# A change to a kernel

A Trainium2 kernel in raw Bass for eight cores. Each change is traced through the code before it is run; then its result is given, and at the end why.

## The inputs

From the reference program:

~~~python
kernel_name = 'mk_seq_postln_d1_jaxref_1024_c6b7c8'
~~~

The reference program's inputs, by name, type and shape, before any split over the cores:

~~~text
L0_attn_x: float32 [8, 2048, 1024]
L0_attn_Wq: float32 [1024, 1024]
L0_attn_bq: float32 [1024]
L0_attn_Wk: float32 [1024, 1024]
L0_attn_bk: float32 [1024]
L0_attn_Wv: float32 [1024, 1024]
L0_attn_bv: float32 [1024]
L0_attn_Wo: float32 [1024, 1024]
L0_attn_bo: float32 [1024]
L0_attn_Wrf: float32 [1, 16, 64, 64]
L0_ffn_base_W: float32 [1024, 1024]
L0_ffn_base_b: float32 [1024]
L0_ffn_disc_mu: float32 [8, 1024]
L0_ffn_disc_sigma: float32 [8, 1024]
L0_ffn_down_W: float32 [8, 1024, 64]
L0_ffn_down_b: float32 [8, 64]
L0_ffn_up_W: float32 [8, 64, 1024]
L0_ffn_up_b: float32 [8, 1024]
L0_ffn_conv_W: float32 [8, 1024, 1024]
L0_ffn_conv_b: float32 [8, 1024]
~~~

## The kernel

This version passes the check below. Parts that the changes do not touch are left out, as marked.

~~~python
from contextlib import ExitStack
import numpy as np
import concourse.bass as bass
import concourse.mybir as mybir
from concourse.bass_utils import run_bass_kernel_spmd
F32 = mybir.dt.float32
BF16 = mybir.dt.bfloat16
AF = mybir.ActivationFunctionType
ALU = mybir.AluOpType
AX = mybir.AxisListType
NCORES = 8
L = 2048
D = 1024
C = 8
LT = 16
E = 8
EPS_ATTN = 1e-6
EPS_LN = 1e-5
W3_H = 0
W3_MSEL = 2048
W3_WD = 3072
W3_WU = 3584
W3_CB = 4104
W3_BB = 3072
Y_MSTAT = 3072
Y_MCOLS = 3264
Y_LTERM = 3280
Y_DISC = 3408
Y_MTMP = 3600
S_TOK = 1
S_FT = 10
S_DEN = 11
S_WO = 20
S_ADD = 21
S_RS = 22
S_AP = 23
S_X2T = 24
NSTEP = S_X2T + 31
NST = 10
LAST = [0, 10, 1, 2, 11, 3, 4, 12, 5, 6, 13, 7, 8, 14, 9, 15]
def build_program():
    nc = bass.Bass("TRN2", target_bir_lowering=False)
    def din(name, shape, dt=F32):
        return nc.dram_tensor(name, shape, dt, kind="ExternalInput").ap()
    xT = din("xT", [128, C * L])
    xtok = din("xtok", [L, D])
    xtok_t = xtok.rearrange("(t p) d -> p t d", p=128)
    wq = din("wq", [128, C * D])
    wk = din("wk", [128, C * D])
# ... lines 50 to 54 left out
    wuaug = din("wuaug", [E * 128, C * 65])
    wct = [din(f"wct{i}", [E * 128, 2 * D]) for i in range(4)]
    smalls = din("smalls", [128, 152])
    rows3 = din("rows3", [1, 3 * D])
# ... lines 59 to 66 left out
    out = nc.dram_tensor("out", [L, D], F32, kind="ExternalOutput").ap()
    out_t = out.rearrange("(t p) d -> t p d", p=128)
    with ExitStack() as ctx:
        def sb(name, shape, dt=BF16):
            return ctx.enter_context(nc.sbuf_tensor(name, shape, dt))
        def pst(name):
            return ctx.enter_context(nc.psum_tensor(name, [128, 512], F32))
        xt = sb("xt", [128, 16384])
        xr = sb("xr", [128, 16384])
        ekr = sb("ekr", [128, 16384])
        w1 = sb("w1", [128, 8192])
        w2 = sb("w2", [128, 8192])
        w3 = sb("w3", [128, 8192])
        w4 = sb("w4", [128, 8192])
        yt = sb("yt", [128, 8192])
# ... lines 82 to 88 left out
        onesf_s = sb("onesf_s", [128, 128], F32)
# ... lines 90 to 96 left out
        mxhl = sb("mxhl", [128, 256])
        lsum = sb("lsum", [128, 16], F32)
        pick = sb("pick", [128, 32], F32)
        rowidx = sb("rowidx", [128, 1], mybir.dt.uint32)
        expidx = sb("expidx", [128, 1], mybir.dt.uint32)
        bdcol = sb("bdcol", [64, 1], F32)
        lnst = sb("lnst", [128, 80], F32)
        epscol = sb("epscol", [128, 1], F32)
        acc = gt.bitcast(F32)[:, 0:1024]
        acct = [gt.bitcast(F32)[:, 1024 + i * 128:1152 + i * 128] for i in range(2)]
        zst = [yt.bitcast(F32)[:, i * 1024:(i + 1) * 1024] for i in range(3)]
        mstat = yt.bitcast(F32)[:, Y_MSTAT:Y_MSTAT + 192]
        mcols = yt.bitcast(F32)[:, Y_MCOLS:Y_MCOLS + 16]
        lterm = yt.bitcast(F32)[:, Y_LTERM:Y_LTERM + 128]
        discw = yt.bitcast(F32)[:, Y_DISC:Y_DISC + 192]
        mtmp = yt.bitcast(F32)[:, Y_MTMP:Y_MTMP + 64]
        bb = w3.bitcast(F32)[64:65, W3_BB:W3_BB + 1024]
        zf = [ekr.bitcast(F32)[:, i * 1024:(i + 1) * 1024] for i in range(8)]
        zf += [w2.bitcast(F32)[:, i * 1024:(i + 1) * 1024] for i in range(NST - 8)]
        pb = [pst(f"pb{i}") for i in range(8)]
        pbb = [p.bitcast(BF16) for p in pb]
        def sem(name):
            return ctx.enter_context(nc.semaphore(name))
        d_const = sem("d_const")
        d_w0 = sem("d_w0")
        d_ident = sem("d_ident")
        d_wk = [sem(f"d_wk{i}") for i in range(8)]
        d_x0 = [sem(f"d_x0_{i}") for i in range(4)]
# ... lines 125 to 131 left out
        d_wbase = sem("d_wbase")
        d_bb = sem("d_bb")
        d_wd = sem("d_wd")
# ... lines 135 to 145 left out
        g_mm = sem("g_mm")
# ... lines 147 to 150 left out
        den_mm = sem("den_mm")
        wo_mm = sem("wo_mm")
        x2t_mm = sem("x2t_mm")
        loss_mm = sem("loss_mm")
        m_mm = sem("m_mm")
        base_mm = sem("base_mm")
        h_mm = sem("h_mm")
# ... lines 158 to 162 left out
        q_ev = sem("q_ev")
        eq_ex = sem("eq_ex")
        den_ln = sem("den_ln")
# ... lines 166 to 170 left out
        h_ev = sem("h_ev")
# ... lines 172 to 181 left out
        dblk_ev = sem("dblk_ev")
# ... lines 183 to 185 left out
        mx_rd = sem("mx_rd")
# ... lines 187 to 189 left out
        res_ad = sem("res_ad")
# ... lines 191 to 193 left out
        x2t_ev = sem("x2t_ev")
        mst_bn = sem("mst_bn")
        m_ch = sem("m_ch")
        l_ch = sem("l_ch")
        e_ch = sem("e_ch")
# ... lines 199 to 202 left out
        st_ad = sem("st_ad")
# ... lines 204 to 208 left out
        g_hone = sem("g_hone")
        def kt(i):
            return kring[:, (i % 3) * 512:(i % 3) * 512 + 512]
        def k2(i):
            return kring[:, 1536 + (i % 3) * 512:2048 + (i % 3) * 512]
        def lnd(i):
            return kring.bitcast(F32)[:, (i % 2) * 512:(i % 2) * 512 + 512]
        def rd(i):
            return kring[:, 2048 + (i % 2) * 512:2560 + (i % 2) * 512]
        def shf(ltb):
            return nring[0:32, (ltb % 2) * 512:(ltb % 2) * 512 + 512]
        def qt(i):
            return ekr[:, (i % 12) * 512:(i % 12) * 512 + 512]
        def phi(i):
            return ekr[:, 6144 + (i % 18) * 512:6656 + (i % 18) * 512]
        def dblk(c):
            return ekr[:, 15360 + c * 128:15488 + c * 128]
        def w0(c):
            return w0pb[:, c * 128:c * 128 + 128]
        def x2t(lt, kc):
            b = (lt // 4) * 4096 + kc * 512 + (lt % 4) * 128
            return xt[:, b:b + 128]
        def mxpart(ltb, part):
            m = mxhl[:, (ltb % 2) * 128:(ltb % 2) * 128 + 128]
            return m.rearrange("p (j x) -> p j x", j=4)[:, :, part * 16:part * 16 + 16]
        def ek4(i):
            ltb, c = divmod(i, 8)
            e = ekr[:, ltb * 4096:ltb * 4096 + 4096].rearrange("p (j f) -> p j f", j=4)
            return e[:, :, c * 128:c * 128 + 128]
        def lns(lt):
            return lnst[:, (lt % 4) * 20:(lt % 4) * 20 + 20]
        blk = ctx.enter_context(nc.Block())
        @blk.tensor
        def _(t):
            for i in range(33):
                if i < 32:
# ... lines 245 to 251 left out
                    for kc in range(C):
                        if i == 0 and kc % 2 == 0:
                            t.wait_ge(d_x0[kc // 2], 16)
                        mm = t.matmul(pb[i % 2][:, 0:512],
                                      w1[:, c * 1024 + kc * 128:c * 1024 + kc * 128 + 128],
                                      xt[:, ltb * 4096 + kc * 512:ltb * 4096 + kc * 512 + 512],
                                      start=(kc == 0), stop=(kc == C - 1))
                    mm.then_inc(k_mm, 1)
                if i >= 1:
                    n = i - 1
# ... lines 262 to 266 left out
                    for j in range(4):
# ... lines 268 to 270 left out
                        mm = t.matmul(o, k2(n)[:, j * 128:j * 128 + 128], negmask_s[:],
                                      start=False, stop=True)
                    mm.then_inc(ek_mm, 1)
            t.wait_ge(ek_ex, 32)
            for g in range(16):
# ... lines 276 to 278 left out
                for lt in range(LT):
                    if g == 0 and lt % 4 == 0:
                        t.wait_ge(d_xr[lt // 4], 16)
                    mm = t.matmul(pb[g % 4][:, 0:512],
                                  xr[:, lt * 1024 + kc * 128:lt * 1024 + kc * 128 + 128],
                                  ekr[:, lt * 1024 + half * 512:lt * 1024 + half * 512 + 512],
                                  start=(lt == 0), stop=(lt == LT - 1))
                mm.then_inc(y_mm, 1)
                if g == 1:
                    t.wait_ge(acc_a, 24)
                    t.wait_ge(d_const, 80)
                    for c in range(C):
                        mm = t.matmul(pb[4][:, c:c + 1], acc[:, c * 128:c * 128 + 128],
                                      onesf_s[:, 0:1], start=True, stop=True)
                    mm.then_inc(dcol_mm, 1)
                if g == 3:
                    t.wait_ge(d_ch, 1)
                    t.matmul(pb[5][:, 0:8], blk1_s[:], dcol[:, 0:8], start=True,
                             stop=True).then_inc(z_mm, 1)
                if g == 5:
                    t.wait_ge(d_ch, 5)
# ... lines 300 to 303 left out
                    t.matmul(pb[4][0:1, 128:256], dbf[:, 8:9], identb_s[:], start=True,
                             stop=True).then_inc(drow_mm, 1)
            t.wait_ge(d_wv, 16)
            t.wait_ge(d_wo, 16)
# ... lines 308 to 310 left out
            for s in range(C + 1):
                if s < C:
# ... lines 313 to 318 left out
                    t.matmul(pb[s % 2][:, 0:128], kring[0:1, s * 128:s * 128 + 128],
                             kring[0:1, 2048 + s * 128:2176 + s * 128],
                             start=False, stop=True).then_inc(n_mm, 1)
                if s >= 1:
                    c = s - 1
                    t.wait_ge(nt_ev, c + 1)
                    for half in range(2):
                        if c >= 2:
                            t.wait_ge((g_eva, g_evv)[half], c - 1)
                        o = pb[2 + 2 * (c % 2) + half][:, 0:512]
                        mm = t.matmul(o, nring[:, c * 128:c * 128 + 128],
                                      w4[:, c * 1024 + half * 512:c * 1024 + half * 512 + 512],
                                      start=True, stop=(c > 0))
                        if c == 0:
                            mm = t.matmul(o, dprow[:],
                                          kring[0:1, 1024 + half * 512:1536 + half * 512],
                                          start=False, stop=True)
                        mm.then_inc(g_mm, 1)
            def base(lt, oh, bank, alone):
                for kc in range(C):
                    wb = kc * 1024 + oh * 512
                    mm = t.matmul(bank[:, 0:512], x2t(lt, kc), w1[:, wb:wb + 512],
                                  start=(kc == 0), stop=(alone and kc == C - 1))
                return mm
            def base_aside(lt):
                t.wait_ge(x2t_ev, lt + 1)
                if lt == 0:
                    t.wait_ge(d_wbase, 16)
                    t.wait_ge(q_ev, 32)
                if lt == 1:
                    t.wait_ge(mx_rd, 32)
                    t.wait_ge(eq_ex, 32)
                if lt == 2:
                    t.wait_ge(den_ln, 32)
                    t.wait_ge(res_ad, 32)
                if lt >= 3:
                    t.wait_ge(st_ad, lt - 2)
                base(lt, 0, pb[2 * (lt % 3)], True)
                base(lt, 1, pb[2 * (lt % 3) + 1], True).then_inc(base_mm, 1)
            for g in range(NSTEP):
                n = g
                if n < 32:
                    ltb, c = divmod(n, 8)
                    if n == 0:
                        t.wait_ge(d_wq, 16)
                        t.wait_ge(nt_ev, 8)
                    if n >= 2:
                        t.wait_ge(q_ev, n - 1)
                    for kc in range(C):
                        wb = kc * 1024 + c * 128
                        xb = ltb * 4096 + kc * 512
                        mm = t.matmul(pb[n % 2][:, 0:512], w2[:, wb:wb + 128],
                                      xt[:, xb:xb + 512], start=(kc == 0), stop=(kc == C - 1))
                    mm.then_inc(q_mm, 1)
                n = g - S_DEN
                if 0 <= n < 32:
                    if n == 0:
                        t.wait_ge(dblk_ev, 1)
                    t.wait_ge(eq_ex, n + 1)
                    if n >= 1:
                        t.wait_ge(den_ln, n)
                    t.matmul(pb[4][:, 0:512], dblk(n % 8), phi(n), start=True,
                             stop=True).then_inc(den_mm, 1)
                n = g - S_TOK
                if 0 <= n < 32:
                    t.wait_ge(q_ev, n + 1)
                    if n == 0:
                        t.wait_ge(g_eva, 8)
                        t.wait_ge(g_evv, 8)
                    if n >= 1:
                        t.wait_ge(mx_rd, n)
                    for j in range(4):
                        mm = t.matmul(pb[2][:, j * 128:j * 128 + 128],
                                      qt(n)[:, j * 128:j * 128 + 128], w0(n % 8), start=True,
                                      stop=True)
                    mm.then_inc(s_mm, 1)
                n = g - S_WO
                if 0 <= n < 32:
                    lt, half = divmod(n, 2)
                    if n % 8 == 0:
                        t.wait_ge(phn, n + 8)
                    if n >= 2:
                        t.wait_ge(res_ad, n - 1)
                    for c in range(C):
                        mm = t.matmul(pb[5 + half][:, 0:512],
                                      phi((lt // 4) * 8 + c)[:, (lt % 4) * 128:
                                                             (lt % 4) * 128 + 128],
                                      gt[:, c * 1024 + half * 512:c * 1024 + half * 512 + 512],
                                      start=(c == 0), stop=(c == C - 1))
                    mm.then_inc(wo_mm, 1)
                if g % 8 == 1 and 9 <= g <= 33:
                    ltb = (g - 9) // 8
                    t.wait_ge(mx_lo, ltb + 1)
                    if g > S_X2T:
                        t.wait_ge(x2t_ev, (g - S_X2T - 1) // 2 + 1)
                    for j in range(4):
                        b = (ltb % 2) * 128 + j * 32
                        mm = t.transpose(pbb[7][0:32, j * 128:j * 128 + 128], mxhl[:, b:b + 32],
                                         identb_s[:])
                    mm.then_inc(mxt_mm, 1)
                n = g - S_FT
                if 0 <= n < 32:
                    ltb, c = divmod(n, 8)
                    if n == 0:
                        t.wait_ge(d_ind, 16)
                    if c == 0:
                        t.wait_ge(shf_ev, ltb + 1)
                    if n >= 1:
                        t.wait_ge(eq_ex, n)
                    t.matmul(pb[3][:, 0:512], w0(c), qt(n), start=True, stop=False)
                    t.matmul(pb[3][:, 0:512], w3[0:32, c * 128:c * 128 + 128], shf(ltb),
                             start=False, stop=True).then_inc(st_mm, 1)
                if g >= S_X2T and (g - S_X2T) % 2 == 0:
                    lt = (g - S_X2T) // 2
                    t.wait_ge(x2_ap, lt + 1)
                    if lt >= 1:
                        t.wait_ge(x2t_ev, lt)
                    t.wait_ge(shf_ev, min(4, (g - 1) // 8))
                    for c in range(C):
                        mm = t.transpose(pbb[7][:, c * 128:c * 128 + 128],
                                         xr[:, lt * 1024 + c * 128:lt * 1024 + c * 128 + 128],
                                         identb_s[:])
                    mm.then_inc(x2t_mm, 1)
                if g >= NSTEP - 3:
                    base_aside(g - NSTEP + 3)
            for lt in range(3, NST):
                base_aside(lt)
                if lt == 3:
                    t.wait_ge(l_ch, 4)
                    t.wait_ge(x2t_ev, LT)
                    t.matmul(pb[6][:, 0:8], onesf_s[:], lsum[:, 0:8], start=True,
                             stop=True).then_inc(loss_mm, 1)
                if 6 <= lt <= 9:
                    ltb = lt - 6
                    if ltb == 0:
                        t.wait_ge(d_wd, 16)
                        t.wait_ge(e_ch, 2)
                    if ltb >= 2:
                        t.wait_ge(h_ev, ltb - 1)
                    for kc in range(C):
                        mm = t.matmul(pb[6 + ltb % 2][0:64, 0:512],
                                      w3[:, W3_WD + kc * 64:W3_WD + kc * 64 + 64],
                                      xt[:, ltb * 4096 + kc * 512:ltb * 4096 + kc * 512 + 512],
                                      start=(kc == 0), stop=(kc == C - 1))
                    mm.then_inc(h_mm, 1)
            t.wait_ge(d_wu, 16)
            t.wait_ge(h_ev, 4)
            for kc in range(C):
                if kc % 2 == 0:
                    t.wait_ge(d_wct[kc // 2], 16)
                for oh in range(2):
                    mm = t.matmul(pb[6 + oh][0:65, 0:512],
                                  w3[:, W3_WU + kc * 65:W3_WU + kc * 65 + 65],
                                  w4[:, kc * 1024 + oh * 512:kc * 1024 + oh * 512 + 512],
                                  start=(kc == 0), stop=(kc == C - 1))
            mm.then_inc(m_mm, 1)
            for i, lt in enumerate(LAST):
                if i == 0:
                    t.wait_ge(st_ad, NST)
                if i >= 4:
                    t.wait_ge(o_ap, i - 3)
                for oh in range(2):
                    bank = pb[2 * (i % 4) + oh]
                    if lt >= NST:
                        base(lt, oh, bank, False)
                        t.matmul(bank[:, 0:512], identb_s[:],
                                 xr[:, lt * 1024 + oh * 512:lt * 1024 + oh * 512 + 512],
                                 start=False, stop=False)
                    if i == 0 and oh == 0:
                        t.wait_ge(m_ev, 1)
                        t.wait_ge(mb_ad, 1)
                        t.wait_ge(g_hone, 1)
                    mm = t.matmul(bank[:, 0:512], w3[0:65, W3_H + lt * 128:W3_H + lt * 128 + 128],
                                  w3[0:65, W3_MSEL + oh * 512:W3_MSEL + oh * 512 + 512],
                                  start=(lt < NST), stop=True)
                mm.then_inc(out_mm, 1)
        @blk.scalar
        def _(a):
            a.preload_act_table_set("natural_log_exp_and_others")
            a.wait_ge(d_const, 80)
# ... lines 499 to 516 left out
            for c in range(C):
                a.wait_ge(g_mm, 2 * c + 1)
                a.activation(gt[:, c * 1024:c * 1024 + 512], pb[2 + 2 * (c % 2)][:, 0:512],
                             AF.Identity, bias=0.0, scale=1.0).then_inc(g_eva, 1)
            a.wait_ge(v_eps, 1)
            for g in range(NSTEP):
# ... lines 523 to 532 left out
                if n < 32:
# ... lines 534 to 536 left out
                    a.activation(qt(n), pb[n % 2][:, 0:512], AF.Identity,
                                 bias=smallsb[:, n % 8:n % 8 + 1], scale=1.0).then_inc(q_ev, 1)
                n = g - S_DEN
                if 0 <= n < 32:
                    a.wait_ge(den_mm, n + 1)
                    a.activation(lnd(n), pb[4][:, 0:512], AF.Ln, bias=0.0,
                                 scale=1.0).then_inc(den_ln, 1)
                    a.wait_ge(den_ln, n + 1)
                    if n >= 2:
                        a.wait_ge(phn, n - 1)
# ... lines 547 to 557 left out
                if 0 <= n < 32:
                    a.wait_ge(st_mm, n + 1)
                    if n >= 18:
                        a.wait_ge(wo_mm, (n - 18) // 8 * 8 + 8)
                    a.activation(phi(n), pb[3][:, 0:512], AF.Exp, bias=0.0,
                                 scale=1.0).then_inc(eq_ex, 1)
            a.wait_ge(v_bd, 3)
            for ltb in range(4):
                a.wait_ge(h_mm, ltb + 1)
                a.activation(w3[0:64, W3_H + ltb * 512:W3_H + ltb * 512 + 512],
                             pb[6 + ltb % 2][0:64, 0:512], AF.Relu, bias=bdcol[:],
                             scale=1.0).then_inc(h_ev, 1)
            a.wait_ge(m_mm, 1)
            a.activation(w3[0:64, W3_MSEL:W3_MSEL + 512], pb[6][0:64, 0:512], AF.Identity,
# ... lines 572 to 591 left out
        def _(v):
# ... lines 593 to 633 left out
            for c in range(C):
                x = v.tensor_scalar(dblk(c), blk1_s[:], dcol[:, 16 + c:17 + c], None, ALU.mult)
            x.then_inc(dblk_ev, 1)
            for s in range(C + 1):
                if s < C:
# ... lines 639 to 647 left out
                if s >= 1:
                    c = s - 1
                    v.wait_ge(g_mm, 2 * c + 2)
                    v.tensor_copy(gt[:, c * 1024 + 512:c * 1024 + 1024],
                                  pb[3 + 2 * (c % 2)][:, 0:512]).then_inc(g_evv, 1)
# ... lines 653 to 663 left out
            v.tensor_mul(iv3[:, :, 2, :], mu3, mi3).then_inc(v_disc, 1)
            v.tensor_scalar(iv3[:, :, 1, :], mi3, -2.0 / 1024.0, None, ALU.mult)
            v.wait_ge(v_disc, 4)
            v.tensor_scalar(iv3[:, :, 0, :], iv3[:, :, 0, :], 1.0 / 1024.0, None, ALU.mult)
            v.tensor_reduce(lsum[:, 8:16], iv3[:, :, 2, :].rearrange("p c e -> p e c"), AX.X,
                            ALU.add).then_inc(v_disc, 1)
            v.wait_ge(v_disc, 5)
            v.tensor_scalar(lsum[:, 8:16], lsum[:, 8:16], 1.0 / 1024.0, None,
                            ALU.mult).then_inc(v_disc, 1)
            pending = []
            for g in range(NSTEP):
                lt, odd = divmod(g - S_AP, 2)
                if 0 <= lt < LT and odd == 0:
                    ls = lns(lt)
                    v.wait_ge(rsa, lt + 1)
                    v.scalar_tensor_tensor(ls[:, 16:17], ls[:, 12:13], -1.0, ls[:, 15:16],
                                           ALU.mult, ALU.mult).then_inc(nma, 1)
                n = g - S_ADD
                if 0 <= n < 32:
                    lt, half = divmod(n, 2)
                    z = zst[lt % 3][:, half * 512:half * 512 + 512]
                    ls = lns(lt)
                    v.wait_ge(wo_mm, n + 1)
                    if lt >= 3:
                        v.wait_ge(x2_ap, lt - 2)
                    v.tensor_add(z, pb[5 + half][:, 0:512],
                                 xr[:, lt * 1024 + half * 512:lt * 1024 + half * 512 + 512]
                                 ).then_inc(res_ad, 1)
                    v.wait_ge(res_ad, n + 1)
                    v.bn_stats(ls[:, half * 6:half * 6 + 6], z).then_inc(bna, 1)
                    if half == 1:
                        v.wait_ge(bna, n + 1)
                        v.bn_aggr(ls[:, 12:14], ls[:, 0:12]).then_inc(aga, 1)
                n = g - S_TOK
                if 0 <= n < 32:
# ... lines 699 to 702 left out
                    v.tensor_reduce(m4[:, :, c, :],
                                    pb[2][:].rearrange("p (j h f) -> p j h f", j=4, h=2), AX.X,
                                    ALU.max, negate=True).then_inc(mx_rd, 1)
                    if c == 7:
                        m3 = m.rearrange("p (j x) -> p j x", j=4)
                        v.wait_ge(mx_rd, n + 1)
                        if ltb >= 2:
                            v.wait_ge(mxt_mm, ltb - 1)
# ... lines 711 to 713 left out
                if g % 8 == 1 and 9 <= g <= 33:
                    ltb = (g - 9) // 8
                    v.wait_ge(mxt_mm, ltb + 1)
                    v.tensor_copy(shf(ltb), pbb[7][0:32, 0:512]).then_inc(shf_ev, 1)
                lt, odd = divmod(g - S_X2T, 2)
                if 0 <= lt < LT and odd == 0:
                    v.wait_ge(x2t_mm, lt + 1)
                    v.tensor_copy(
                        xt[:, (lt // 4) * 4096:(lt // 4) * 4096 + 4096].rearrange(
                            "p (c l) -> p c l", c=C)[:, :, (lt % 4) * 128:(lt % 4) * 128 + 128],
                        pbb[7][:].rearrange("p (c l) -> p c l", c=C)).then_inc(x2t_ev, 1)
                    if lt % 4 == 3:
                        pending.extend((c, lt // 4) for c in range(C))
                for c, q in pending[:1] if g < NSTEP - 1 else pending:
                    v.wait_ge(x2t_ev, 4 * q + 4)
                    v.bn_stats(mstat[:, c * 24 + q * 6:c * 24 + q * 6 + 6],
                               xt[:, q * 4096 + c * 512:q * 4096 + c * 512 + 512]
                               ).then_inc(mst_bn, 1)
                del pending[:1 if g < NSTEP - 1 else 8]
            v.wait_ge(mst_bn, 32)
            for c in range(C):
                x = v.bn_aggr(mcols[:, c * 2:c * 2 + 2], mstat[:, c * 24:c * 24 + 24])
            x.then_inc(m_ch, 1)
            m3 = mcols.rearrange("p (c k) -> p c k", c=C)
            v.wait_ge(m_ch, 1)
            v.tensor_mul(mtmp[:, 0:8], m3[:, :, 0], m3[:, :, 0]).then_inc(m_ch, 1)
            v.wait_ge(m_ch, 2)
            v.tensor_add(m3[:, :, 1], m3[:, :, 1], mtmp[:, 0:8]).then_inc(m_ch, 1)
            def put_aside(lt):
                b0 = pb[2 * (lt % 3)]
                b1 = pb[2 * (lt % 3) + 1]
                v.wait_ge(base_mm, lt + 1)
                v.tensor_add(zf[lt][:, 0:512], b0[:, 0:512], xr[:, lt * 1024:lt * 1024 + 512])
                v.tensor_add(zf[lt][:, 512:1024], b1[:, 0:512],
                             xr[:, lt * 1024 + 512:lt * 1024 + 1024]).then_inc(st_ad, 1)
            lt4 = lterm.rearrange("p (k c e) -> p k c e", k=2, c=C)
            v.wait_ge(m_ch, 3)
            v.tensor_mul(lt4[:, 0], iv3[:, :, 0, :], m3[:, :, 1:2].to_broadcast([128, C, 8]))
            v.tensor_mul(lt4[:, 1], iv3[:, :, 1, :],
                         m3[:, :, 0:1].to_broadcast([128, C, 8])).then_inc(l_ch, 2)
            v.wait_ge(l_ch, 2)
            v.tensor_reduce(lsum[:, 0:8], lterm.rearrange("p (k e) -> p e k", e=8), AX.X,
                            ALU.add).then_inc(l_ch, 1)
            v.wait_ge(l_ch, 3)
            v.tensor_add(lsum[:, 0:8], lsum[:, 0:8], lsum[:, 8:16]).then_inc(l_ch, 1)
            put_aside(0)
            v.wait_ge(loss_mm, 1)
            v.tensor_reduce(pick[:, 0:1], pb[6][:, 0:8], AX.X, ALU.min).then_inc(e_ch, 1)
            v.wait_ge(e_ch, 1)
            v.tensor_scalar(pick[:, 8:16], pb[6][:, 0:8], pick[:, 0:1], None,
                            ALU.is_equal).then_inc(e_ch, 1)
            v.wait_ge(e_ch, 2)
            v.scalar_tensor_tensor(pick[:, 16:24], pick[:, 8:16], -8.0, eidx_s[:], ALU.mult,
                                   ALU.add).then_inc(e_ch, 1)
            v.wait_ge(e_ch, 3)
            v.tensor_reduce(pick[:, 24:25], pick[:, 16:24], AX.X, ALU.min).then_inc(e_ch, 1)
            v.wait_ge(e_ch, 4)
            v.tensor_scalar(rowidx[:], pick[:, 24:25], 128.0, pidx_s[:], ALU.mult, ALU.add)
            v.tensor_copy(expidx[:], pick[:, 24:25]).then_inc(v_idx, 1)
            v.tensor_scalar(pick[0:64, 0:8], pick[0:64, 16:24], pick[0:64, 24:25], None,
                            ALU.is_equal).then_inc(v_bd, 1)
            v.wait_ge(v_bd, 1)
            v.tensor_mul(pick[0:64, 8:16], smallsb[0:64, 144:152],
                         pick[0:64, 0:8]).then_inc(v_bd, 1)
            v.wait_ge(v_bd, 2)
            v.tensor_reduce(bdcol[:], pick[0:64, 8:16], AX.X, ALU.add).then_inc(v_bd, 1)
            for lt in range(1, NST):
                put_aside(lt)
            v.wait_ge(d_cb, 16)
            v.wait_ge(d_bb, 16)
            v.tensor_add(bb, bb, w3[64:65, W3_CB:W3_CB + 1024]).then_inc(v_cb, 1)
            v.wait_ge(m_mm, 1)
            v.wait_ge(v_cb, 1)
            v.tensor_add(w3[64:65, W3_MSEL:W3_MSEL + 512], pb[6][64:65, 0:512],
                         bb[:, 0:512])
            v.tensor_add(w3[64:65, W3_MSEL + 512:W3_MSEL + 1024], pb[7][64:65, 0:512],
                         bb[:, 512:1024]).then_inc(mb_ad, 1)
            z_done = 0
            for i, lt in enumerate(LAST):
                ls = lns(i)
                b0 = pb[2 * (i % 4)]
                b1 = pb[2 * (i % 4) + 1]
                v.wait_ge(out_mm, i + 1)
                if lt < NST:
                    v.tensor_add(b0[:, 0:512], b0[:, 0:512], zf[lt][:, 0:512])
                    v.tensor_add(b1[:, 0:512], b1[:, 0:512], zf[lt][:, 512:1024]).then_inc(z_ad, 1)
                    z_done += 1
                    v.wait_ge(z_ad, z_done)
                if i >= 4:
                    v.wait_ge(o_ap, i - 3)
                v.bn_stats(ls[:, 0:6], b0[:, 0:512])
                v.bn_stats(ls[:, 6:12], b1[:, 0:512]).then_inc(bnb, 1)
                v.wait_ge(bnb, i + 1)
                v.bn_aggr(ls[:, 12:14], ls[:, 0:12]).then_inc(agb, 1)
                v.wait_ge(rsb, i + 1)
                v.scalar_tensor_tensor(ls[:, 16:17], ls[:, 12:13], -1.0, ls[:, 15:16],
                                       ALU.mult, ALU.mult).then_inc(nmb, 1)
        @blk.sync
        def _(sp):
            for dst, ext in ((smallsb, smalls), (onesf_s, onesf), (blk1_s, blk1),
                             (pidx_s, pidx), (eidx_s, eidx)):
                sp.dma_start(dst[:], ext).then_inc(d_const, 16)
            sp.wait_ge(n_mm, 8)
            sp.dma_start(bb, rows3[0:1, 2048:3072]).then_inc(d_bb, 16)
            for i, lt in enumerate(LAST):
                sp.wait_ge(o_ap, i + 1)
                sp.dma_start(out_t[lt], zst[i % 3]).then_inc(d_out[i % 3], 16)
            sp.wait_ge(d_out[0], 16 * 6)
            sp.wait_ge(d_out[1], 16 * 5)
            sp.wait_ge(d_out[2], 16 * 5)
        @blk.gpsimd
        def _(g):
# ... lines 826 to 838 left out
            for i in range(4):
                g.dma_start(xr[:, i * 4096:(i + 1) * 4096].rearrange("p (t d) -> p t d", t=4),
                            xtok_t[:, i * 4:(i + 1) * 4, :]).then_inc(d_xr[i], 16)
            g.dma_start(w3[:], wv).then_inc(d_wv, 16)
            g.dma_start(w4[:], wo).then_inc(d_wo, 16)
            g.dma_start(w2[:], wq).then_inc(d_wq, 16)
            g.wait_ge(ek_mm, 32)
            g.dma_start(kring[0:1, 0:2048], rows3[0:1, 0:2048]).then_inc(d_rows, 16)
            g.dma_start(w1[:], wbase).then_inc(d_wbase, 16)
            g.wait_ge(n_mm, 8)
            g.dma_start(w3[0:32, 0:1024], indhl).then_inc(d_ind, 16)
            g.memset(w3[64:65, W3_H:W3_H + 2048], 1.0).then_inc(g_hone, 1)
            g.wait_ge(g_hone, 1)
            for n in range(32):
                g.wait_ge(rden, n + 1)
                g.tensor_mul(phi(n), phi(n), rd(n)).then_inc(phn, 1)
            by_row = bass.IndirectOffsetOnAxis(ap=rowidx[:, 0:1], axis=0)
            g.wait_ge(g_mm, 16)
            g.wait_ge(v_idx, 1)
            g.indirect_dma_start(w3[:, W3_WD:W3_WD + 512], None, downw, by_row
                                 ).then_inc(d_wd, 16)
            g.indirect_dma_start(w3[:, W3_WU:W3_WU + 520], None, wuaug, by_row
                                 ).then_inc(d_wu, 16)
            for i in range(4):
                g.indirect_dma_start(w4[:, i * 2048:(i + 1) * 2048], None, wct[i],
                                     by_row).then_inc(d_wct[i], 16)
            g.indirect_dma_start(w3[:, W3_CB:W3_CB + 1024], None, convb,
                                 bass.IndirectOffsetOnAxis(ap=expidx[:, 0:1], axis=0)
                                 ).then_inc(d_cb, 16)
    return nc
def _chunkT(wT):
    m = wT.shape[1]
    return np.ascontiguousarray(
        wT.reshape(8, 128, m).transpose(1, 0, 2).reshape(128, 8 * m))
def prep_inputs(inp):
# ... lines 874 to 905 left out
    wct = (convW.transpose(0, 2, 1).reshape(8, 8, 128, 1024)
           .transpose(0, 2, 1, 3).reshape(1024, 8192))
# ... lines 908 to 933 left out
    shared["eidx"] = np.tile(np.arange(8, 16, dtype=f32), (128, 1))
    b1 = np.zeros((128, 128), f32)
# ... lines 936 to 951 left out
    return in_maps
def kernel(**inputs):
    in_maps = prep_inputs(inputs)
    nc = build_program()
    res = run_bass_kernel_spmd(nc, in_maps, core_ids=list(range(NCORES)))
    return np.stack([np.asarray(r["out"], np.float32) for r in res.results], axis=0)
~~~

## The check

Each version is built for the chip and then run in the instruction-level simulator with its race detector on. The run must end, and the outputs must be finite and agree with the reference within bounds. A version can fail by a data race, a semaphore race, a deadlock, NaN or inf, wrong values, a read of memory that it has not written, or a refusal by the build. The simulator fills memory that was never written with NaN and refuses most reads of bytes that still belong to an earlier tile. The race detector takes semaphore waits and drains, with what follows from them, as order. Queue order serves between TensorE's matmuls and transposes, except in the row-tile case below; on another engine it does not order a compute instruction's write after an earlier compute instruction's read, whatever the distance. It also counts as data races, when nothing orders them, two engines on one PSUM bank and 32-partition quadrant, reads included; two matmuls from different row tiles of one tiling mode into one bank and quadrant; and two Pool instructions in which different Q7 cores both read or both write the same 16 partitions, the cores being counted from each operand's start partition. A wait on an engine's compute instruction covers its earlier compute instructions. Most reads of SBUF or PSUM bytes last written under another tensor's name are refused, padding included.

## Change 1, to the kernel above

~~~diff
--- before.py
+++ after.py
@@ -23,10 +23,10 @@
 W3_CB = 4104
 W3_BB = 3072
 Y_MSTAT = 3072
-Y_MCOLS = 3264
-Y_LTERM = 3280
-Y_DISC = 3408
-Y_MTMP = 3600
+Y_MCOLS = 3312
+Y_LTERM = 3328
+Y_DISC = 3456
+Y_MTMP = 3648
 S_TOK = 1
 S_FT = 10
 S_DEN = 11
@@ -36,8 +36,11 @@
 S_AP = 23
 S_X2T = 24
 NSTEP = S_X2T + 31
-NST = 10
-LAST = [0, 10, 1, 2, 11, 3, 4, 12, 5, 6, 13, 7, 8, 14, 9, 15]
+NST = 9
+HELD = (9, 11, 10)
+LAST = [9, 11, 10, 0, 1, 12, 2, 3, 13, 4, 5, 14, 6, 7, 15, 8]
+PART = (3, 7, 11, 14, 15)
+BSTEP = [32, 34, 36, 38, 40, 42, 44, 46, 48, 50, 52, 53]
 def build_program():
     nc = bass.Bass("TRN2", target_bir_lowering=False)
     def din(name, shape, dt=F32):
@@ -105,14 +108,16 @@
         acc = gt.bitcast(F32)[:, 0:1024]
         acct = [gt.bitcast(F32)[:, 1024 + i * 128:1152 + i * 128] for i in range(2)]
         zst = [yt.bitcast(F32)[:, i * 1024:(i + 1) * 1024] for i in range(3)]
-        mstat = yt.bitcast(F32)[:, Y_MSTAT:Y_MSTAT + 192]
+        mstat = yt.bitcast(F32)[:, Y_MSTAT:Y_MSTAT + 240]
         mcols = yt.bitcast(F32)[:, Y_MCOLS:Y_MCOLS + 16]
         lterm = yt.bitcast(F32)[:, Y_LTERM:Y_LTERM + 128]
         discw = yt.bitcast(F32)[:, Y_DISC:Y_DISC + 192]
         mtmp = yt.bitcast(F32)[:, Y_MTMP:Y_MTMP + 64]
         bb = w3.bitcast(F32)[64:65, W3_BB:W3_BB + 1024]
-        zf = [ekr.bitcast(F32)[:, i * 1024:(i + 1) * 1024] for i in range(8)]
-        zf += [w2.bitcast(F32)[:, i * 1024:(i + 1) * 1024] for i in range(NST - 8)]
+        zf = [w2.bitcast(F32)[:, i * 1024:(i + 1) * 1024] for i in range(4)]
+        zf += [w4.bitcast(F32)[:, i * 1024:(i + 1) * 1024] for i in range(4)]
+        zf += [ekr.bitcast(F32)[:, i * 1024:(i + 1) * 1024] for i in range(NST - 8)]
+        wc = ekr[:, 8192:16384]
         pb = [pst(f"pb{i}") for i in range(8)]
         pbb = [p.bitcast(BF16) for p in pb]
         def sem(name):
@@ -340,21 +345,9 @@
                     mm = t.matmul(bank[:, 0:512], x2t(lt, kc), w1[:, wb:wb + 512],
                                   start=(kc == 0), stop=(alone and kc == C - 1))
                 return mm
-            def base_aside(lt):
+            def base_aside(lt, oh, bank):
                 t.wait_ge(x2t_ev, lt + 1)
-                if lt == 0:
-                    t.wait_ge(d_wbase, 16)
-                    t.wait_ge(q_ev, 32)
-                if lt == 1:
-                    t.wait_ge(mx_rd, 32)
-                    t.wait_ge(eq_ex, 32)
-                if lt == 2:
-                    t.wait_ge(den_ln, 32)
-                    t.wait_ge(res_ad, 32)
-                if lt >= 3:
-                    t.wait_ge(st_ad, lt - 2)
-                base(lt, 0, pb[2 * (lt % 3)], True)
-                base(lt, 1, pb[2 * (lt % 3) + 1], True).then_inc(base_mm, 1)
+                base(lt, oh, bank, True).then_inc(base_mm, 1)
             for g in range(NSTEP):
                 n = g
                 if n < 32:
@@ -370,15 +363,6 @@
                         mm = t.matmul(pb[n % 2][:, 0:512], w2[:, wb:wb + 128],
                                       xt[:, xb:xb + 512], start=(kc == 0), stop=(kc == C - 1))
                     mm.then_inc(q_mm, 1)
-                n = g - S_DEN
-                if 0 <= n < 32:
-                    if n == 0:
-                        t.wait_ge(dblk_ev, 1)
-                    t.wait_ge(eq_ex, n + 1)
-                    if n >= 1:
-                        t.wait_ge(den_ln, n)
-                    t.matmul(pb[4][:, 0:512], dblk(n % 8), phi(n), start=True,
-                             stop=True).then_inc(den_mm, 1)
                 n = g - S_TOK
                 if 0 <= n < 32:
                     t.wait_ge(q_ev, n + 1)
@@ -406,6 +390,14 @@
                                       gt[:, c * 1024 + half * 512:c * 1024 + half * 512 + 512],
                                       start=(c == 0), stop=(c == C - 1))
                     mm.then_inc(wo_mm, 1)
+                if g in BSTEP:
+                    i = BSTEP.index(g)
+                    if i == 0:
+                        t.wait_ge(d_wbase, 16)
+                        t.wait_ge(q_ev, 32)
+                    if i >= 2:
+                        t.wait_ge(st_ad, i - 1)
+                    base_aside(i // 2, i % 2, pb[i % 2])
                 if g % 8 == 1 and 9 <= g <= 33:
                     ltb = (g - 9) // 8
                     t.wait_ge(mx_lo, ltb + 1)
@@ -416,6 +408,15 @@
                         mm = t.transpose(pbb[7][0:32, j * 128:j * 128 + 128], mxhl[:, b:b + 32],
                                          identb_s[:])
                     mm.then_inc(mxt_mm, 1)
+                n = g - S_DEN
+                if 0 <= n < 32:
+                    if n == 0:
+                        t.wait_ge(dblk_ev, 1)
+                    t.wait_ge(eq_ex, n + 1)
+                    if n >= 1:
+                        t.wait_ge(den_ln, n)
+                    t.matmul(pb[4][:, 0:512], dblk(n % 8), phi(n), start=True,
+                             stop=True).then_inc(den_mm, 1)
                 n = g - S_FT
                 if 0 <= n < 32:
                     ltb, c = divmod(n, 8)
@@ -439,28 +440,36 @@
                                          xr[:, lt * 1024 + c * 128:lt * 1024 + c * 128 + 128],
                                          identb_s[:])
                     mm.then_inc(x2t_mm, 1)
-                if g >= NSTEP - 3:
-                    base_aside(g - NSTEP + 3)
-            for lt in range(3, NST):
-                base_aside(lt)
-                if lt == 3:
-                    t.wait_ge(l_ch, 4)
-                    t.wait_ge(x2t_ev, LT)
-                    t.matmul(pb[6][:, 0:8], onesf_s[:], lsum[:, 0:8], start=True,
-                             stop=True).then_inc(loss_mm, 1)
-                if 6 <= lt <= 9:
-                    ltb = lt - 6
-                    if ltb == 0:
-                        t.wait_ge(d_wd, 16)
-                        t.wait_ge(e_ch, 2)
-                    if ltb >= 2:
-                        t.wait_ge(h_ev, ltb - 1)
-                    for kc in range(C):
-                        mm = t.matmul(pb[6 + ltb % 2][0:64, 0:512],
-                                      w3[:, W3_WD + kc * 64:W3_WD + kc * 64 + 64],
-                                      xt[:, ltb * 4096 + kc * 512:ltb * 4096 + kc * 512 + 512],
-                                      start=(kc == 0), stop=(kc == C - 1))
-                    mm.then_inc(h_mm, 1)
+            t.wait_ge(mx_rd, 32)
+            t.wait_ge(eq_ex, 32)
+            base_aside(6, 0, pb[2])
+            base_aside(6, 1, pb[3])
+            t.wait_ge(den_ln, 32)
+            base_aside(7, 0, pb[4])
+            t.wait_ge(res_ad, 32)
+            t.wait_ge(l_ch, 4)
+            t.matmul(pb[6][:, 0:8], onesf_s[:], lsum[:, 0:8], start=True,
+                     stop=True).then_inc(loss_mm, 1)
+            base_aside(7, 1, pb[5])
+            t.wait_ge(st_ad, 14)
+            base_aside(8, 0, pb[2])
+            base_aside(8, 1, pb[3])
+            t.wait_ge(d_wd, 16)
+            t.wait_ge(e_ch, 2)
+            t.wait_ge(x2t_ev, 16)
+            for ltb in range(4):
+                if ltb >= 2:
+                    t.wait_ge(h_ev, ltb - 1)
+                for kc in range(C):
+                    mm = t.matmul(pb[6 + ltb % 2][0:64, 0:512],
+                                  w3[:, W3_WD + kc * 64:W3_WD + kc * 64 + 64],
+                                  xt[:, ltb * 4096 + kc * 512:ltb * 4096 + kc * 512 + 512],
+                                  start=(kc == 0), stop=(kc == C - 1))
+                mm.then_inc(h_mm, 1)
+            for i, n_st in ((0, 12), (2, 16), (1, 18)):
+                t.wait_ge(st_ad, n_st)
+                for oh in range(2):
+                    base(HELD[i], oh, pb[2 * i + oh], False)
             t.wait_ge(d_wu, 16)
             t.wait_ge(h_ev, 4)
             for kc in range(C):
@@ -469,18 +478,17 @@
                 for oh in range(2):
                     mm = t.matmul(pb[6 + oh][0:65, 0:512],
                                   w3[:, W3_WU + kc * 65:W3_WU + kc * 65 + 65],
-                                  w4[:, kc * 1024 + oh * 512:kc * 1024 + oh * 512 + 512],
+                                  wc[:, kc * 1024 + oh * 512:kc * 1024 + oh * 512 + 512],
                                   start=(kc == 0), stop=(kc == C - 1))
             mm.then_inc(m_mm, 1)
             for i, lt in enumerate(LAST):
-                if i == 0:
-                    t.wait_ge(st_ad, NST)
                 if i >= 4:
                     t.wait_ge(o_ap, i - 3)
                 for oh in range(2):
                     bank = pb[2 * (i % 4) + oh]
                     if lt >= NST:
-                        base(lt, oh, bank, False)
+                        if lt not in HELD:
+                            base(lt, oh, bank, False)
                         t.matmul(bank[:, 0:512], identb_s[:],
                                  xr[:, lt * 1024 + oh * 512:lt * 1024 + oh * 512 + 512],
                                  start=False, stop=False)
@@ -670,6 +678,12 @@
             v.wait_ge(v_disc, 5)
             v.tensor_scalar(lsum[:, 8:16], lsum[:, 8:16], 1.0 / 1024.0, None,
                             ALU.mult).then_inc(v_disc, 1)
+            def half_aside(i, b):
+                lt, oh = divmod(i, 2)
+                v.wait_ge(base_mm, i + 1)
+                v.tensor_add(zf[lt][:, oh * 512:oh * 512 + 512], pb[b][:, 0:512],
+                             xr[:, lt * 1024 + oh * 512:lt * 1024 + oh * 512 + 512]
+                             ).then_inc(st_ad, 1)
             pending = []
             for g in range(NSTEP):
                 lt, odd = divmod(g - S_AP, 2)
@@ -722,30 +736,27 @@
                         xt[:, (lt // 4) * 4096:(lt // 4) * 4096 + 4096].rearrange(
                             "p (c l) -> p c l", c=C)[:, :, (lt % 4) * 128:(lt % 4) * 128 + 128],
                         pbb[7][:].rearrange("p (c l) -> p c l", c=C)).then_inc(x2t_ev, 1)
-                    if lt % 4 == 3:
-                        pending.extend((c, lt // 4) for c in range(C))
-                for c, q in pending[:1] if g < NSTEP - 1 else pending:
-                    v.wait_ge(x2t_ev, 4 * q + 4)
-                    v.bn_stats(mstat[:, c * 24 + q * 6:c * 24 + q * 6 + 6],
-                               xt[:, q * 4096 + c * 512:q * 4096 + c * 512 + 512]
-                               ).then_inc(mst_bn, 1)
-                del pending[:1 if g < NSTEP - 1 else 8]
-            v.wait_ge(mst_bn, 32)
+                    if lt in PART:
+                        pending.extend((c, PART.index(lt)) for c in range(C))
+                n = 8 if g == NSTEP - 1 else 4 if g >= NSTEP - 3 else 1
+                for c, q in pending[:n]:
+                    lo = PART[q - 1] + 1 if q else 0
+                    b = (lo // 4) * 4096 + c * 512 + (lo % 4) * 128
+                    v.wait_ge(x2t_ev, PART[q] + 1)
+                    v.bn_stats(mstat[:, c * 30 + q * 6:c * 30 + q * 6 + 6],
+                               xt[:, b:b + (PART[q] + 1 - lo) * 128]).then_inc(mst_bn, 1)
+                del pending[:n]
+                if g - 1 in BSTEP:
+                    half_aside(BSTEP.index(g - 1), BSTEP.index(g - 1) % 2)
+            v.wait_ge(mst_bn, 40)
             for c in range(C):
-                x = v.bn_aggr(mcols[:, c * 2:c * 2 + 2], mstat[:, c * 24:c * 24 + 24])
+                x = v.bn_aggr(mcols[:, c * 2:c * 2 + 2], mstat[:, c * 30:c * 30 + 30])
             x.then_inc(m_ch, 1)
             m3 = mcols.rearrange("p (c k) -> p c k", c=C)
             v.wait_ge(m_ch, 1)
             v.tensor_mul(mtmp[:, 0:8], m3[:, :, 0], m3[:, :, 0]).then_inc(m_ch, 1)
             v.wait_ge(m_ch, 2)
             v.tensor_add(m3[:, :, 1], m3[:, :, 1], mtmp[:, 0:8]).then_inc(m_ch, 1)
-            def put_aside(lt):
-                b0 = pb[2 * (lt % 3)]
-                b1 = pb[2 * (lt % 3) + 1]
-                v.wait_ge(base_mm, lt + 1)
-                v.tensor_add(zf[lt][:, 0:512], b0[:, 0:512], xr[:, lt * 1024:lt * 1024 + 512])
-                v.tensor_add(zf[lt][:, 512:1024], b1[:, 0:512],
-                             xr[:, lt * 1024 + 512:lt * 1024 + 1024]).then_inc(st_ad, 1)
             lt4 = lterm.rearrange("p (k c e) -> p k c e", k=2, c=C)
             v.wait_ge(m_ch, 3)
             v.tensor_mul(lt4[:, 0], iv3[:, :, 0, :], m3[:, :, 1:2].to_broadcast([128, C, 8]))
@@ -756,7 +767,8 @@
                             ALU.add).then_inc(l_ch, 1)
             v.wait_ge(l_ch, 3)
             v.tensor_add(lsum[:, 0:8], lsum[:, 0:8], lsum[:, 8:16]).then_inc(l_ch, 1)
-            put_aside(0)
+            half_aside(12, 2)
+            half_aside(13, 3)
             v.wait_ge(loss_mm, 1)
             v.tensor_reduce(pick[:, 0:1], pb[6][:, 0:8], AX.X, ALU.min).then_inc(e_ch, 1)
             v.wait_ge(e_ch, 1)
@@ -777,8 +789,8 @@
                          pick[0:64, 0:8]).then_inc(v_bd, 1)
             v.wait_ge(v_bd, 2)
             v.tensor_reduce(bdcol[:], pick[0:64, 8:16], AX.X, ALU.add).then_inc(v_bd, 1)
-            for lt in range(1, NST):
-                put_aside(lt)
+            for i, b in ((14, 4), (15, 5), (16, 2), (17, 3)):
+                half_aside(i, b)
             v.wait_ge(d_cb, 16)
             v.wait_ge(d_bb, 16)
             v.tensor_add(bb, bb, w3[64:65, W3_CB:W3_CB + 1024]).then_inc(v_cb, 1)
@@ -853,14 +865,14 @@
                 g.wait_ge(rden, n + 1)
                 g.tensor_mul(phi(n), phi(n), rd(n)).then_inc(phn, 1)
             by_row = bass.IndirectOffsetOnAxis(ap=rowidx[:, 0:1], axis=0)
-            g.wait_ge(g_mm, 16)
+            g.wait_ge(wo_mm, 32)
             g.wait_ge(v_idx, 1)
             g.indirect_dma_start(w3[:, W3_WD:W3_WD + 512], None, downw, by_row
                                  ).then_inc(d_wd, 16)
             g.indirect_dma_start(w3[:, W3_WU:W3_WU + 520], None, wuaug, by_row
                                  ).then_inc(d_wu, 16)
             for i in range(4):
-                g.indirect_dma_start(w4[:, i * 2048:(i + 1) * 2048], None, wct[i],
+                g.indirect_dma_start(wc[:, i * 2048:(i + 1) * 2048], None, wct[i],
                                      by_row).then_inc(d_wct[i], 16)
             g.indirect_dma_start(w3[:, W3_CB:W3_CB + 1024], None, convb,
                                  bass.IndirectOffsetOnAxis(ap=expidx[:, 0:1], axis=0)
~~~

### Trace

1. The diff, in order.
- Constants: `mstat` grows to 240 floats; mcols, lterm, discw and mtmp shift up by 48 inside `yt`. `NST = 9`; HELD, LAST, PART and BSTEP are new or changed.
- `zf` moves to `w2` (0-3), `w4` (4-7) and `ekr` (8); `wc = ekr[:, 8192:16384]`.
- PE: `base_aside` now does one half and increments `base_mm` per half. The den matmul moves below Wo, base and the mxt transposes.
- PE: a BSTEP block on pb0/pb1, then a straight tail on pb2-pb7, HELD bases, and M reading `wc`.
- DVE: `half_aside` with `st_ad` per half, five-part `bn_stats`, and `v.wait_ge(mst_bn, 40)`.
- Pool: waits `wo_mm` 32 instead of `g_mm` 16, and gathers wct into `wc`.

2. Layout of `yt`. mstat is 3072..3312, mcols ..3328, lterm ..3456, discw ..3648, mtmp ..3712. `yt` has 8192 bf16, which is 4096 floats. The regions touch without overlap, and zst ends at 3072. Per chunk, `c * 30 + q * 6 + 6` peaks at 7*30+24+6 = 240. The layout is sound.

3. `zf` in `w2`. Do the q projections still read `w2` when zf[0] is written? The last q matmul is at g=31. The first base is at g=32, and `v.wait_ge(base_mm, i + 1)` precedes the write. Matmuls complete in program order, so that increment covers q. zf[4..7] lie in `w4`, last read by the g matmuls before the step loop; the same wait covers them. Closed by that wait.

4. `wc` over phi and dblk. phi occupies 6144..15360 of `ekr`, dblk 15360..16384, so `wc` overlaps both. Wo's last read is at g = 20+31 = 51; den's last, which reads dblk, is at g = 42. `g.wait_ge(wo_mm, 32)` follows both in PE order. Pool's own phi products reach PE through `phn`, which Wo waited for (`t.wait_ge(phn, n + 8)`). zf[8] is bf16 columns 0..2048, below `wc`. Closed.

5. BSTEP on PE and DVE. i=0 at g=32 uses pb0, after `q_ev` 32. i=2 at g=36 waits `st_ad` 1, from half_aside(0), which DVE issues at g=33. i=6 at g=44 waits 5, from half_aside(4) at DVE g=41. i=11 at g=53 waits 10, from half_aside(9) at g=51; half_aside(11) falls at g=54. All twelve have a DVE partner. Tile 5 needs `x2t_ev` 6, and that tile's transpose is at g=34. No cycle and no unevacuated bank.

6. Moved den matmul. Could Wo now wait for a den behind it? Wo n=0 at g=20 needs `phn` 8; dens 0..7 run at g=11..18. Wo n=24 at g=44 needs `phn` 32; den 31 runs at g=42. ACT's exp n=18, in step 28, needs `wo_mm` 8, given by Wo 7 at g=27; n=26, in step 36, needs 16, given at g=35. Closed. Part of ACT's step body is left out, but its numbering is unchanged.

7. The five-part statistics, counted. `NSTEP = 24 + 31 = 55`, so g runs to 54. A tile lt is transposed at g = 24 + 2*lt, and eight entries are appended when `lt in PART`:
- lt=3 at g=30, lt=7 at g=38, lt=11 at g=46, lt=14 at g=52, lt=15 at g=54. Total 40 entries.
The number taken is `n = 8 if g == NSTEP - 1 else 4 if g >= NSTEP - 3 else 1`: 1 up to g=51, 4 at g=52 and 53, 8 at g=54.

8. Draining by hand.
- g=30..37: eight entries, one per step; pending ends at 0, `mst_bn` at 8.
- g=38..45: the same; `mst_bn` 16, pending 0.
- g=46..51: eight appended at 46, six taken; pending 2, `mst_bn` 22.
- g=52: eight appended, pending 10, four taken; pending 6, `mst_bn` 26.
- g=53: nothing appended (odd step); four taken; pending 2, `mst_bn` 30.
- g=54: eight appended, pending 10; n=8, so eight taken; pending 2, `mst_bn` 38.
The loop ends with (6, 4) and (7, 4) still in `pending`.

9. Does anything drain those two, or increment `mst_bn` otherwise? The old code took the entire list at the last step (`if g < NSTEP - 1 else pending`); the new one caps it at 8. After the loop comes `v.wait_ge(mst_bn, 40)` directly. The only printed `.then_inc(mst_bn, 1)` is the loop's. In the old version four groups gave 4*8 = 32, matching `v.wait_ge(mst_bn, 32)`, so no left-out increment was needed for that count. `n` is assigned just before the slice and not altered between. The semaphore stops at 38.

10. Consequence. DVE sits at `mst_bn` >= 40 with no other engine able to raise it. `m_ch` and `l_ch` stay at 0 on that path. PE runs base 6 into pb2/pb3 and base 7 half 0 into pb4, then stops at `t.wait_ge(l_ch, 4)`. Pool waits for `v_idx`, which DVE never issues; sync waits for `o_ap`. The run cannot end.

11. Could something fail before that? Up to g=54 the new accesses are the base matmuls, half_aside and the new `bn_stats` slices. lo=12 gives b = 12288 + c*512 with 384 columns; lo=15 gives b = 12288 + c*512 + 384 with 128 columns. Both stay inside one chunk, and `v.wait_ge(x2t_ev, PART[q] + 1)` orders them after the copies. half_aside reads `xr` after `base_mm`, whose base waited for `x2t_ev`, itself behind `x2_ap`. In the tail, pb2 and pb3 are taken after `mx_rd` 32 and `eq_ex` 32, pb4 after `den_ln` 32. The den and phi reads on PE precede these in order. No race appears before the stall.

12. Places past the stall, briefly. PE's `st_ad` 14 before base 8 matches half_aside(12) and (13) on pb2/pb3. HELD waits 12, 16, 18 match the evacuations of pb0/pb1, pb4/pb5 and pb2/pb3. `HELD = (9, 11, 10)` equals the first three of LAST. These look consistent but are not reached to the end.

13. Forecast. The sure fault, on every schedule, is the count: 38 increments against a wait for 40. It leaves DVE stopped and the others behind it. No earlier memory fault was found, so the run should end as a hang.

Verdict before the run: it deadlocks (chance of passing: 2 in 100).

### Result

The version deadlocked.

~~~text
DeadlockException: Deadlock detected!
simulate(): machine quiescent with 5 timeline(s) still parked — deadlock:
  Core 0: DVE is stuck at I-4186 (EventSemaphore, just before kernel.py:753): mst_bn (Sem195) is 38 and must be >= 40. Everything found on this core that adds to it has run; DVE I-4183 (BNStats, kernel.py:746) is the last in program order.
  Core 0: PE is stuck at I-2398 (EventSemaphore, just before kernel.py:451): l_ch (Sem197) is 0 and must be >= 4. DVE I-4201 (TensorTensor, kernel.py:763) would add 2, but comes 15 instructions after I-4186, where DVE is stuck; 2 more instructions would add to it.
  Core 0: PL is stuck at I-4535 (EventSemaphore, just before kernel.py:870): v_idx (Sem199) is 0 and must be >= 1. DVE I-4220 (TensorCopy, kernel.py:784) would add 1, but comes 34 instructions after I-4186, where DVE is stuck.
  Core 0: ACT is stuck at I-3305 (EventSemaphore, just before kernel.py:575): v_bd (Sem200) is 0 and must be >= 3. DVE I-4221 (TensorScalarPtr, kernel.py:785) would add 1, but comes 35 instructions after I-4186, where DVE is stuck; 2 more instructions would add to it.
  Core 0: SP is stuck at I-4401 (EventSemaphore, just before kernel.py:832): o_ap (Sem174) is 0 and must be >= 1. ACT I-3323 (Activation, kernel.py:595) would add 1, but comes 18 instructions after I-3305, where ACT is stuck; 15 more instructions would add to it.
~~~

## Trying a fix

Steps 8 and 9 found this fault: DVE is parked with `mst_bn` at 38 against 40 because `n = 8` at g=54 leaves two of ten entries in `pending`. PE, PL, ACT and SP only follow. The last step has to empty the list, as the earlier version did.

~~~diff
--- before.py
+++ after.py
@@ -739,5 +739,5 @@
                     if lt in PART:
                         pending.extend((c, PART.index(lt)) for c in range(C))
-                n = 8 if g == NSTEP - 1 else 4 if g >= NSTEP - 3 else 1
+                n = len(pending) if g == NSTEP - 1 else 4 if g >= NSTEP - 3 else 1
                 for c, q in pending[:n]:
                     lo = PART[q - 1] + 1 if q else 0
~~~

At g=54 all ten entries are taken, two of group 3 and eight of group 4, so `mst_bn` reaches 40 and every chunk has five parts. The two extra `bn_stats` read `xt` behind the same `x2t_ev` waits. The risk lies in what the stall hid: the merge of unequal parts, the held bases, and `wc`. Their printed waits and banks agree; left-out ACT lines remain a small doubt. Chance of passing: 90 in 100.

The patched version passed the check.

The pass confirms that emptying `pending` at g = 54 ends the run, and that no race or wrong value behind the stall shows in this check; the patched version was not run on a chip. The patch cures the fault without a new wait line; the two further entries only repeat the loop's wait for `x2t_ev`. It gives up only the fixed cap on the last step, which now issues ten `bn_stats` instead of eight.

## Why change 1 failed

The rule comes from the code: a wait passes only if the increments issued add up to at least the value it asks for. Here the wait for all 40 comes directly after the loop, with no drain of the list between, so the per-step quotas must take everything that is queued by the last trip. Before the change, `else pending` in the last step did so whatever was left. A chip would hang as well (not run); the Trainium skill's page on debugging hangs names an unsatisfiable semaphore wait as a cause.

The trace in hindsight. Steps 7 to 9 decided it, and they hold: the queue and drain totals, and a wait for the full count directly after the loop. The message confirms them, and with them step 10's stops for PE, Pool and sync.

Step 6 leaned on ACT's partly omitted step body for den and exp. The pass of the patched version bears out in the simulator what steps 3, 4, 11 and 12 argued from the code: the `zf` and `wc` placement, the HELD waits and the tail's bank reuse. The run named no second fault.

To carry over. When a software-pipelined work list gets more batches and a per-step quota, total the items taken step by step through the last trip, and in any drain between the loop and the wait, and compare that with the final semaphore wait, especially where a take-everything last step becomes a fixed number.
